# Reordering of the sync queue's expert prefetches: the loads of the scatter index and weight table (`to_i`) in the mixture-of-experts phase

A Trainium2 kernel in raw Bass, reviewed for correctness before it was run.

## The reference

~~~python
import numpy as np
import jax
import jax.numpy as jnp
def _softmax(x, axis=-1):
    return jax.nn.softmax(x, axis=axis)
def _gelu(x):
    return jax.nn.gelu(x, approximate=True)
def _silu(x):
    return jax.nn.silu(x)
def _sigmoid(x):
    return jax.nn.sigmoid(x)
def _layernorm(x, axis=-1, eps=1e-05):
    m = jnp.mean(x, axis=axis, keepdims=True)
    v = jnp.var(x, axis=axis, keepdims=True)
    return (x - m) / jnp.sqrt(v + eps)
def _scatter_add(tgt, idx, src, axis=0):
    return tgt.at[idx].add(src)
def _segment_sum(src, seg, n):
    return jax.ops.segment_sum(src, seg, n)
kernel_name = 'mk_xattn_ffn_d1_seqx_r4_7472c3'
def setup_inputs(seed: int=0):
    np.random.seed(seed)
    _w = jnp.asarray
    def _rec_inputs():
        import jax
        import jax.numpy as jnp
        _rk = jax.random.key(seed)
        x = -0.0003929 + 0.9999 * jax.random.normal(jax.random.fold_in(_rk, 1), (64, 128, 512), jnp.float32)
        _lenS = 128 - jax.random.randint(jax.random.fold_in(_rk, 7), (64,), 0, max(1, 128 // 4) + 1, jnp.int32)
        _lenS2 = 128 - jax.random.randint(jax.random.fold_in(_rk, 8), (64,), 0, max(1, 128 // 4) + 1, jnp.int32)
        _ctx_2048P = jax.random.normal(jax.random.fold_in(_rk, 11), (64, 16, 512), jnp.float32)
        _ctx_2048c = jax.random.dirichlet(jax.random.fold_in(_rk, 511), 0.3 * jnp.ones((16,), jnp.float32), (64, 128))
        _ctx_2048t = jnp.einsum('bsk,bkd->bsd', _ctx_2048c, _ctx_2048P)
        _ctx_2048t = _ctx_2048t * jax.lax.rsqrt(jnp.mean(jnp.square(_ctx_2048t)) + 1e-12) * 0.953939
        ctx_2048 = 4.13588e-05 + 0.999923 * (_ctx_2048t + 0.3 * jax.random.normal(jax.random.fold_in(_rk, 611), (64, 128, 512), jnp.float32))
        return (x, ctx_2048)
    x, ctx_2048 = _rec_inputs()
    def _L0_xattn_setup():
        import jax, jax.numpy as jnp
        import numpy as np
        HIDDEN = 512
        N_HEADS = 16
        N_KV_HEADS = 4
        HEAD_DIM = 128
        EPS = 1e-06
        def rms_norm(x, w, eps=EPS):
            xf = x.astype(jnp.float32)
            var = jnp.mean(xf * xf, axis=-1, keepdims=True)
            return w * (xf * jax.lax.rsqrt(var + eps)).astype(x.dtype)
        key = jax.random.key(seed)
        ks = jax.random.split(key, 8)
        B, S, S_ENC = (4, 512, 256)
        inner = N_HEADS * HEAD_DIM
        kv_dim = N_KV_HEADS * HEAD_DIM
        s = 0.02
        return {'hidden_states': jax.random.normal(ks[0], (B, S, HIDDEN), jnp.float32), 'encoder_hidden_states': jax.random.normal(ks[1], (B, S_ENC, HIDDEN), jnp.float32), 'Wq': jax.random.normal(ks[2], (HIDDEN, inner), jnp.float32) * s, 'Wk': jax.random.normal(ks[3], (HIDDEN, kv_dim), jnp.float32) * s, 'Wv': jax.random.normal(ks[4], (HIDDEN, kv_dim), jnp.float32) * s, 'Wo': jax.random.normal(ks[5], (inner, HIDDEN), jnp.float32) * s, 'q_norm_w': jnp.ones((HEAD_DIM,), jnp.float32), 'k_norm_w': jnp.ones((HEAD_DIM,), jnp.float32)}
    _L0_xattn_all = _L0_xattn_setup()
    _L0_xattn_in = {k: v for k, v in _L0_xattn_all.items() if k in ('Wq', 'Wk', 'Wv', 'Wo', 'q_norm_w', 'k_norm_w')}
    del _L0_xattn_all
    def _L0_ffn_setup():
        import jax, jax.numpy as jnp
        import numpy as np
        import math
        NUM_EXPERTS = 12
        TOP_K = 2
        CAP_FACTOR = 1.25
        key = jax.random.key(seed)
        k0, k1, k2, k3, k4 = jax.random.split(key, 5)
        B, S, H, F = (4, 1024, 512, 64)
        hidden_states = jax.random.normal(k0, (B, S, H), jnp.float32)
        gate_w = jax.random.normal(k1, (NUM_EXPERTS, H), jnp.float32) * 0.02
        w1 = jax.random.normal(k2, (NUM_EXPERTS, F, H), jnp.float32) * 0.02
        w2 = jax.random.normal(k3, (NUM_EXPERTS, H, F), jnp.float32) * 0.02
        w3 = jax.random.normal(k4, (NUM_EXPERTS, F, H), jnp.float32) * 0.02
        return dict(hidden_states=hidden_states, gate_w=gate_w, w1=w1, w2=w2, w3=w3)
    _L0_ffn_all = _L0_ffn_setup()
    _L0_ffn_in = {k: v for k, v in _L0_ffn_all.items() if k in ('gate_w', 'w1', 'w2', 'w3')}
    del _L0_ffn_all
    return {'x': x, 'ctx_2048': ctx_2048, 'L0_xattn_Wq': _L0_xattn_in['Wq'], 'L0_xattn_Wk': _L0_xattn_in['Wk'], 'L0_xattn_Wv': _L0_xattn_in['Wv'], 'L0_xattn_Wo': _L0_xattn_in['Wo'], 'L0_xattn_q_norm_w': _L0_xattn_in['q_norm_w'], 'L0_xattn_k_norm_w': _L0_xattn_in['k_norm_w'], 'L0_ffn_gate_w': _L0_ffn_in['gate_w'], 'L0_ffn_w1': _L0_ffn_in['w1'], 'L0_ffn_w2': _L0_ffn_in['w2'], 'L0_ffn_w3': _L0_ffn_in['w3']}
def reference(x, ctx_2048, L0_xattn_Wq, L0_xattn_Wk, L0_xattn_Wv, L0_xattn_Wo, L0_xattn_q_norm_w, L0_xattn_k_norm_w, L0_ffn_gate_w, L0_ffn_w1, L0_ffn_w2, L0_ffn_w3):
    import jax
    import jax.numpy as jnp
    def _L0_xattn_ref(hidden_states, encoder_hidden_states, Wq, Wk, Wv, Wo, q_norm_w, k_norm_w):
        import jax, jax.numpy as jnp
        import numpy as np
        HIDDEN = 512
        N_HEADS = 16
        N_KV_HEADS = 4
        HEAD_DIM = 128
        EPS = 1e-06
        def rms_norm(x, w, eps=EPS):
            xf = x.astype(jnp.float32)
            var = jnp.mean(xf * xf, axis=-1, keepdims=True)
            return w * (xf * jax.lax.rsqrt(var + eps)).astype(x.dtype)
        B, S, _ = hidden_states.shape
        S_enc = encoder_hidden_states.shape[1]
        groups = N_HEADS // N_KV_HEADS
        scale = 1.0 / HEAD_DIM ** 0.5
        q = (hidden_states @ Wq).reshape(B, S, N_HEADS, HEAD_DIM)
        k = (encoder_hidden_states @ Wk).reshape(B, S_enc, N_KV_HEADS, HEAD_DIM)
        v = (encoder_hidden_states @ Wv).reshape(B, S_enc, N_KV_HEADS, HEAD_DIM)
        q = rms_norm(q, q_norm_w)
        k = rms_norm(k, k_norm_w)
        k = jnp.repeat(k, groups, axis=2)
        v = jnp.repeat(v, groups, axis=2)
        scores = jnp.einsum('bqhd,bkhd->bhqk', q, k) * scale
        probs = jax.nn.softmax(scores, axis=-1)
        out = jnp.einsum('bhqk,bkhd->bqhd', probs, v)
        out = out.reshape(B, S, N_HEADS * HEAD_DIM)
        return out @ Wo
    def _L0_ffn_ref(hidden_states, gate_w, w1, w2, w3):
        import jax, jax.numpy as jnp
        import numpy as np
        import math
        NUM_EXPERTS = 12
        TOP_K = 2
        CAP_FACTOR = 1.25
        B, S, H = hidden_states.shape
        T = B * S
        E = gate_w.shape[0]
        cap = math.ceil(T / E * CAP_FACTOR)
        x = hidden_states.reshape(T, H)
        logits = x @ gate_w.T
        probs = jax.nn.softmax(logits, axis=-1)
        rw, sel = jax.lax.top_k(probs, TOP_K)
        rw = rw / rw.sum(axis=-1, keepdims=True)
        ar_cap = jnp.arange(cap)
        ar_flat = jnp.arange(TOP_K * T, dtype=jnp.int32)
        def per_expert(e, we1, we2, we3):
            mask = sel.T == e
            fm = mask.ravel()
            pos = jnp.cumsum(fm) - 1
            slot_idx = jnp.where(fm & (pos < cap), pos, cap)
            buf = jnp.zeros(cap + 1, jnp.int32).at[slot_idx].set(ar_flat)
            flat = buf[:cap]
            valid = ar_cap < fm.sum()
            tok = flat % T
            slot = flat // T
            xs = x[tok]
            h = jax.nn.silu(xs @ we1.T * (xs @ we3.T)) @ we2.T
            w = jnp.where(valid, rw[tok, slot], 0.0)
            return (tok, h * w[:, None])
        toks, contribs = jax.vmap(per_expert)(jnp.arange(E), w1, w2, w3)
        out = jnp.zeros((T, H), x.dtype).at[toks.ravel()].add(contribs.reshape(-1, H))
        return out.reshape(B, S, H)
    x = x + _L0_xattn_ref(_layernorm(x, axis=-1), ctx_2048, L0_xattn_Wq, L0_xattn_Wk, L0_xattn_Wv, L0_xattn_Wo, L0_xattn_q_norm_w, L0_xattn_k_norm_w)
    x = x + _L0_ffn_ref(_layernorm(x, axis=-1), L0_ffn_gate_w, L0_ffn_w1, L0_ffn_w2, L0_ffn_w3)
    return x
_drawn_inputs = setup_inputs
def setup_inputs(seed=0):
    import zlib
    import numpy as np
    out = dict(_drawn_inputs(seed))
    spreads = {'L0_xattn_q_norm_w': (1.0, 0.6), 'L0_xattn_k_norm_w': (1.0, 0.6)}
    factors = {'L0_ffn_gate_w': 6.026, 'L0_ffn_w1': 5.738, 'L0_ffn_w2': 5.652, 'L0_ffn_w3': 5.732}
    for name, (base, spread) in spreads.items():
        noise = np.random.default_rng([zlib.crc32(name.encode()), seed]).standard_normal(out[name].shape)
        drawn = base * np.exp(spread * noise) if base else spread * noise
        out[name] = jnp.asarray(drawn.astype(out[name].dtype))
    for name, factor in factors.items():
        out[name] = (out[name] * factor).astype(out[name].dtype)
    return out
~~~

## The kernel before

This version passed the check below.

Parts that the change does not touch are left out, as marked.

~~~python
from contextlib import ExitStack
import numpy as np
import concourse.bass as bass
from concourse import mybir
from concourse.alu_op_type import AluOpType as ALU
NB, SEQ, HID = 64, 128, 512
NH, NG, HD = 16, 4, 128
HPG = NH // NG
NC = HID // 128
NU = NB * NG
T = NB * SEQ
E, F = 12, 64
CAP = -(-T * 5 // (4 * E))
NT = -(-CAP // 128)
assert CAP % NT == 0
CP = NT * 128
STRIDE = 2 * CP
LIST1 = E * STRIDE
ROWS = LIST1 + E * CP
BIG = 1 << 20
ATTN_EPS, LN_EPS = 1e-6, 1e-5
LOWEST = float(np.finfo(np.float32).min)
def experts(nc, gt, w13, w2T, out):
    f32, f32r, i32 = mybir.dt.float32, mybir.dt.float32r, mybir.dt.int32
    ACT = mybir.ActivationFunctionType
    wait, wait_apart, sem, pb, ident, ones_b, macc, xn2_d, table_d = (gt[k] for k in (
        "wait", "wait_apart", "sem", "pb", "ident", "ones_b", "macc", "xn2_d", "table_d"))
    with ExitStack() as ctx:
        def sb(name, shape, dt=f32):
            return ctx.enter_context(nc.sbuf_tensor(name, shape, dt))
        tot, first_n = sb("tot", [128, E]), sb("first_n", [128, E], i32)
        w13_s = [sb(f"w13_{i}", [128, NC, 2 * F]) for i in range(2)]
        w2_s = [sb(f"w2_{i}", [2 * F, HID]) for i in range(2)]
        w2_hi, w2_lo, h_parts = sb("w2_hi", [2 * F, HID], f32r), sb("w2_lo", [F, HID], f32r), sb("h_parts", [2 * F, CP], f32r)
        from_i = [sb(f"from_{i}", [128, NT, 2], i32) for i in range(2)]
        to_i = [sb(f"to_{i}", [128, NT, 2], i32) for i in range(2)]
        xg = [sb(f"xg_{i}", [128, NT, HID]) for i in range(2)]
        xgT = sb("xgT", [128, NC, CP])
        h3, g13, eg = (sb(nm, [F, CP]) for nm in ("h3", "g13", "eg"))
        yb = [sb(f"yb_{i}", [128, NT, HID]) for i in range(2)]
        T_B, H_B, Y_B = pb[0:3], pb[3:5], pb[5:8]
        s_tot, s_min, s_n = sem("totals_done"), sem("totals_clipped"), sem("first_n_done")
        d_join = [sem("d_joined_even"), sem("d_joined_odd")]
        d_join0 = [sem("d_joined_0"), sem("d_joined_1")]
        d_w13 = [sem(f"d_w13_{i}") for i in range(2)]
        d_w2 = [sem(f"d_w2_{i}") for i in range(2)]
        d_from = [sem(f"d_from{i}") for i in range(2)]
        d_to = [sem(f"d_to{i}") for i in range(2)]
        d_g = [[sem(f"d_gathered{i}_{t}") for t in range(NT)] for i in range(2)]
        d_add = [sem(f"d_added{i}") for i in range(2)]
        w2_hi_done, w2_lo_done, down_done = sem("w2_hi_done"), sem("w2_lo_done"), sem("down_done")
        xg_used = [sem(f"xg_used{i}") for i in range(2)]
        s_z = sem("xg_zeroed")
        tr_done, ev_done = sem("xg_transposed"), sem("xgT_copied")
        y_done = [sem("y_even"), sem("y_odd")]
        yev_done = [sem("yb_even"), sem("yb_odd")]
        h_done, h3_done, g_done, e_done, dn_done, rc_done, hs_done, hh_done, hl_done = (sem(nm) for nm in (
            "h_done", "h3_copied", "g13_done", "exp_g_done", "den_done", "recip_done", "h_silu_done", "h_hi", "h_lo"))
        block = ctx.enter_context(nc.Block())
        FULL = CAP // NT
        HALF = [(0, 512), (512, CP)]
        CNT = [(NT + 1) // 2, NT // 2]
        PAIRS = E // 2
        def join(eng, e):
            n = eng.value_load(first_n[0:1, e:e + 1], min_val=0, max_val=CAP)
            eng.dma_start(table_d[bass.ds(n + e * STRIDE, CP), :],
                          table_d[LIST1 + e * CP:LIST1 + (e + 1) * CP, :]).then_inc(
                              d_join0[e] if e < 2 else d_join[e % 2], 16)
        @block.sync
        def _(sp):
            def load_w13(j, i):
                sp.dma_start(w13_s[i][:, :, :], w13[2 * j + i]).then_inc(d_w13[i], 16)
            def load_w2(j, i):
                for half in (slice(0, F), slice(F, 2 * F)):
                    sp.dma_start(w2_s[i][half, :], w2T[2 * j + i]).then_inc(d_w2[i], 16)
            def entries(j, i):
                return table_d[bass.ds((2 * j + i) * STRIDE, CAP), :].rearrange("(p t) o -> p t o", t=NT)
            def load_from(j, i):
                sp.dma_start(from_i[i][0:FULL, :, :], entries(j, i)).then_inc(d_from[i], 16)
            def load_to(j, i):
                sp.dma_start(to_i[i][0:FULL, :, :], entries(j, i)).then_inc(d_to[i], 16)
            def ahead_3(j, i):
                n = (j + 1 + i, 1 - i)
                wait_apart(sp, (xg_used[1 - i], j + i + 1))
                load_from(*n)
                wait_apart(sp, (h_done, 2 * (2 * j + i + 2)))
                load_w13(*n)
            def ahead_2(j, i):
                wait_apart(sp, (w2_lo_done, 2 * j + i + 1))
                load_w2(j + 1, i)
                wait_apart(sp, (d_add[i], 16 * NT * (j + 1)))
                load_to(j + 1, i)
            for i in range(2):
                load_w13(0, i)
                load_w2(0, i)
            sp.wait_ge(s_n, 1)
            join(sp, 0)
            join(sp, 2)
            sp.wait_ge(s_z, 4)
            sp.wait_ge(d_join0[0], 16)
            load_from(0, 0)
            join(sp, 4)
            sp.wait_ge(d_join0[1], 16)
            load_from(0, 1)
            for e in range(6, E, 2):
                join(sp, e)
            for i in range(2):
                load_to(0, i)
            for p in range(2):
                sp.wait_ge(d_join[p], 16 * (E // 2 - 1))
            sp.wait_ge(xg_used[0], 1)
            load_from(1, 0)
            sp.wait_ge(h_done, 2)
            load_w13(1, 0)
            with sp.Fori(0, PAIRS - 2) as j:
                for i in range(2):
                    ahead_3(j, i)
                    ahead_2(j, i)
            ahead_3(PAIRS - 2, 0)
            ahead_2(PAIRS - 2, 0)
            ahead_2(PAIRS - 2, 1)
        @block.gpsimd
        def _(pool):
            def gather(j, i):
                wait_apart(pool, (d_from[i], 16 * j + 16), (xg_used[i], j))
                for t in range(NT):
                    nc.gpsimd.indirect_dma_start(
                        out=xg[i][:, t, :], out_offset=None, in_=xn2_d,
                        in_offset=bass.IndirectOffsetOnAxis(ap=from_i[i][:, t, 0:1], axis=0),
                        bounds_check=T - 1, oob_is_err=False).then_inc(d_g[i][t], 16)
            def scatter_add(j, i):
                e = 2 * j + i
                wait_apart(pool, (d_to[i], 16 * j + 16), (d_add[1 - i], 16 * NT * (j + i)))
                for t in range(NT):
                    wait_apart(pool, (yev_done[t % 2], CNT[t % 2] * e + t // 2 + 1))
                    nc.gpsimd.indirect_dma_start(
                        out=out, out_offset=bass.IndirectOffsetOnAxis(ap=to_i[i][:, t, 0:1], axis=0),
                        in_=yb[i][:, t, :], in_offset=None, compute_op=ALU.add).then_inc(d_add[i], 16)
            for tile in from_i + to_i:
                nc.gpsimd.memset(tile[:, :, 1], 0)
                nc.gpsimd.iota(tile[:, :, 0], pattern=[[1, NT]], base=T, channel_multiplier=NT).then_inc(s_z, 1)
            for i in range(2):
                nc.gpsimd.memset(xg[i][:, :, :], 0.0).then_inc(s_z, 1)
            pool.wait_ge(s_z, 6)
            for e in range(3):
                gather(e // 2, e % 2)
            for e in range(2):
                gather((e + 3) // 2, (e + 3) % 2)
                scatter_add(0, e)
            with pool.Fori(1, PAIRS - 2) as j:
                for i in range(2):
                    gather(j + 1 + i, 1 - i)
                    scatter_add(j, i)
            gather(PAIRS - 1, 1)
            for e in range(E - 4, E):
                scatter_add(e // 2, e % 2)
            for i in range(2):
                pool.wait_ge(d_add[i], 16 * NT * PAIRS)
        @block.tensor
        def _(pe):
            def transposes(j, i):
                e = 2 * j + i
                for t in range(NT):
                    pe.wait_ge(d_g[i][t], 16 * (j + 1))
                    wait(pe, ev_done, NT * e + max(0, t - 2))
                    for c in range(NC):
                        tr = nc.tensor.transpose(T_B[t % 3][:, c * 128:(c + 1) * 128],
                                                 xg[i][:, t, c * 128:(c + 1) * 128], ident[:, :])
                    tr.then_inc(tr_done, 1)
            def up(j, i):
                e = 2 * j + i
                pe.wait_ge(tr_done, NT * (e + 1))
                pe.sem_inc(xg_used[i], 1)
                pe.wait_ge(d_w13[i], 16 * (j + 1))
                for k, (lo, hi) in enumerate(HALF):
                    pe.wait_ge(ev_done, NT * e + hi // 128)
                    wait(pe, g_done, 2 * e)
                    for c in range(NC):
                        mm = nc.tensor.matmul(H_B[k][:, 0:hi - lo], w13_s[i][:, c, :], xgT[:, c, lo:hi],
                                              start=(c == 0), stop=(c == NC - 1))
                    mm.then_inc(h_done, 1)
            def down(j, i):
                e = 2 * j + i
                pe.wait_ge(w2_lo_done, e + 1)
                for t in range(NT):
                    p = t % 2
                    if t < 3:
                        for q in range(2):
                            wait(pe, yev_done[q], CNT[q] * e)
                    else:
                        pe.wait_ge(yev_done[1 - p], CNT[1 - p] * e + (t - 3) // 2 + 1)
                    cols = slice(t * 128, (t + 1) * 128)
                    pe.wait_ge(hl_done, 2 * e + (1 if cols.stop <= 512 else 2))
                    nc.tensor.matmul(Y_B[t % 3][:, :], h_parts[:, cols], w2_hi[:, :], start=True, stop=False)
                    nc.tensor.matmul(Y_B[t % 3][:, :], h_parts[0:F, cols], w2_lo[:, :],
                                     start=False, stop=True).then_inc(y_done[p], 1)
                pe.wait_ge(y_done[(NT - 1) % 2], CNT[(NT - 1) % 2] * (e + 1))
                pe.sem_inc(down_done, 1)
            def step(j, i, more=True):
                if more:
                    transposes(j + i, 1 - i)
                    up(j + i, 1 - i)
                down(j, i)
            nc.tensor.matmul(pb[0][:, 0:2 * E], ones_b[:, :], macc[:, :], start=True, stop=True).then_inc(s_tot, 1)
            transposes(0, 0)
            up(0, 0)
            step(0, 0)
            step(0, 1)
            with pe.Fori(1, PAIRS - 1) as j:
                step(j, 0)
                step(j, 1)
            step(PAIRS - 1, 0)
            step(PAIRS - 1, 1, more=False)
        def weigh_outputs(eng, scaled, p, j, i, between=None):
            e = 2 * j + i
            wait(eng, d_to[i], 16 * j + 16)
            wait(eng, d_add[i], 16 * NT * j)
            for n, t in enumerate(range(p, NT, 2)):
                eng.wait_ge(y_done[p], CNT[p] * e + n + 1)
                scaled(yb[i][:, t, :], Y_B[t % 3][:, :], to_i[i][:, t, 1:2].bitcast(f32)).then_inc(yev_done[p], 1)
                if between and n == 1:
                    between()
        @block.scalar
        def _(act):
            def split_h(e, k):
                lo, hi = HALF[k]
                act.wait_ge(hs_done, 2 * e + k + 1)
                wait(act, down_done, e)
                nc.scalar.copy(h_parts[0:F, lo:hi], g13[:, lo:hi]).then_inc(hh_done, 1)
            def first_half(j, i, more=True):
                e = 2 * j + i
                wait(act, h_done, 2 * e)
                for t in range(NT):
                    act.wait_ge(tr_done, NT * e + t + 1)
                    nc.scalar.copy(xgT[:, :, t * 128:(t + 1) * 128],
                                   T_B[t % 3][:, :].rearrange("p (c t) -> p c t", c=NC)).then_inc(ev_done, 1)
                wait(act, g_done, 2 * e)
                for k, (lo, hi) in enumerate(HALF):
                    if more:
                        split_h(e - 1, k)
                    act.wait_ge(h_done, 2 * e + k + 1)
                    nc.scalar.copy(h3[:, lo:hi], H_B[k][F:2 * F, 0:hi - lo]).then_inc(h3_done, 1)
            def split_w2(j, i):
                act.wait_ge(d_w2[i], 32 * (j + 1))
                wait(act, down_done, 2 * j + i)
                nc.scalar.copy(w2_hi[:, :], w2_s[i][:, :]).then_inc(w2_hi_done, 1)
            def exp_g(j, i):
                e = 2 * j + i
                act.wait_ge(g_done, 2 * e + 2)
                wait(act, hs_done, 2 * e)
                nc.scalar.activation(eg[:, :], g13[:, :], ACT.Exp, scale=-1.0).then_inc(e_done, 1)
            def step(j, i, more=True):
                if more:
                    first_half(j + i, 1 - i)
                else:
                    for k in range(2):
                        split_h(2 * j + i, k)
                weigh_outputs(act, lambda o, x, w: nc.scalar.activation(o, x, ACT.Copy, scale=w), 0, j, i,
                              between=(lambda: exp_g(j + i, 1 - i)) if more else None)
                if more:
                    split_w2(j + i, 1 - i)
            act.wait_ge(s_n, 1)
            for e in range(1, E, 2):
                join(act, e)
            first_half(0, 0, more=False)
            exp_g(0, 0)
            split_w2(0, 0)
            step(0, 0)
            step(0, 1)
            with act.Fori(1, PAIRS - 1) as j:
                step(j, 0)
                step(j, 1)
            step(PAIRS - 1, 0)
            step(PAIRS - 1, 1, more=False)
        @block.vector
        def _(dve):
            def products(j, i):
                e = 2 * j + i
                wait(dve, hl_done, 2 * e)
                for k, (lo, hi) in enumerate(HALF):
                    dve.wait_ge(h3_done, 2 * e + k + 1)
                    nc.vector.tensor_tensor(g13[:, lo:hi], H_B[k][0:F, 0:hi - lo], h3[:, lo:hi],
                                            ALU.mult).then_inc(g_done, 1)
            def silu(j, i):
                e = 2 * j + i
                dve.wait_ge(e_done, e + 1)
                nc.vector.tensor_scalar(eg[:, :], eg[:, :], 1.0, None, ALU.add).then_inc(dn_done, 1)
                dve.wait_ge(dn_done, e + 1)
                for k, (lo, hi) in enumerate(HALF):
                    nc.vector.reciprocal(eg[:, lo:hi], eg[:, lo:hi]).then_inc(rc_done, 1)
                    dve.wait_ge(rc_done, 2 * e + k + 1)
                    nc.vector.tensor_tensor(g13[:, lo:hi], g13[:, lo:hi], eg[:, lo:hi], ALU.mult).then_inc(hs_done, 1)
                    if k == 0:
                        dve.wait_ge(w2_hi_done, e + 1)
                        nc.vector.tensor_tensor(w2_lo[:, :], w2_s[i][0:F, :], w2_hi[0:F, :].bitcast(f32),
                                                ALU.subtract).then_inc(w2_lo_done, 1)
                for k, (lo, hi) in enumerate(HALF):
                    dve.wait_ge(hh_done, 2 * e + k + 1)
                    nc.vector.tensor_tensor(h_parts[F:2 * F, lo:hi], g13[:, lo:hi], h_parts[0:F, lo:hi].bitcast(f32),
                                            ALU.subtract).then_inc(hl_done, 1)
            def step(j, i, more=True):
                if more:
                    products(j + i, 1 - i)
                weigh_outputs(dve, lambda o, x, w: nc.vector.tensor_scalar(o, x, w, None, ALU.mult), 1, j, i)
                if more:
                    silu(j + i, 1 - i)
            dve.wait_ge(s_tot, 1)
            nc.vector.tensor_scalar(tot[:, :], pb[0][:, 0:E], float(CAP), None, ALU.min).then_inc(s_min, 1)
            dve.wait_ge(s_min, 1)
            nc.vector.tensor_copy(first_n[:, :], tot[:, :]).then_inc(s_n, 1)
            products(0, 0)
            silu(0, 0)
            step(0, 0)
            step(0, 1)
            with dve.Fori(1, PAIRS - 1) as j:
                step(j, 0)
                step(j, 1)
            step(PAIRS - 1, 0)
            step(PAIRS - 1, 1, more=False)
def build(nc, x, xT, cT, wq, wk, wv, wo, qw, kw, gateT, w13, w2T, out):
    f32, f32r, bf16, i32, u32 = (mybir.dt.float32, mybir.dt.float32r, mybir.dt.bfloat16,
                                 mybir.dt.int32, mybir.dt.uint32)
    ACT = mybir.ActivationFunctionType
    AX = mybir.AxisListType
    xn2_d = nc.dram_tensor("xn2_scratch", (T, HID), f32, kind="Internal").ap()
    table_d = nc.dram_tensor("token_table", (ROWS, 2), i32, kind="Internal").ap()
# ... lines 327 to 333 left out
    def wait_apart(eng, *pairs):
        with ExitStack() as regs:
            values = []
            for s, n in pairs:
# ... lines 338 to 347 left out
    with keep:
        def sem(name):
            return keep.enter_context(nc.semaphore(name))
        def psum(name):
            return keep.enter_context(nc.psum_tensor(name, [128, 512], f32))
        ident = keep.enter_context(nc.sbuf_tensor("ident", [128, 128], f32))
        ones_b = keep.enter_context(nc.sbuf_tensor("ones_b", [128, 128], bf16))
        macc = keep.enter_context(nc.sbuf_tensor("macc", [128, 2 * E], bf16))
        pb = [psum(f"pb{i}") for i in range(8)]
        s_table, s_const = sem("s_table_scattered"), sem("s_const")
        with ExitStack() as ctx:
            def sb(name, shape, dt=f32):
                return ctx.enter_context(nc.sbuf_tensor(name, shape, dt))
# ... lines 361 to 432 left out
            LOTS = ([("k", n) for n in range(NG)] + [("v", n) for n in range(NG)] + [("q", n) for n in range(NH)]
                    + [("o", n) for n in range(NH)])
            NLOT = len(LOTS)
            V_IN, Q_IN = 2 * NG, 2 * NG
            STAGES = (0, 1, 3, 6, 7)
            NST = len(STAGES)
# ... lines 439 to 454 left out
            def _(sp):
# ... lines 456 to 510 left out
                body(1)
                with sp.Fori(2, NB - 1) as b:
                    body(b)
                body(NB - 1, last=True)
# ... lines 515 to 520 left out
            def _(pe):
# ... lines 522 to 530 left out
                PARTS = ((0, 0), (0, 1), (1, 0))
# ... lines 532 to 691 left out
                body(1)
                with pe.Fori(2, NB - 1) as b:
                    body(b)
                body(NB - 1, last=True)
# ... lines 696 to 702 left out
            def _(act):
# ... lines 704 to 816 left out
                body(1)
                with act.Fori(2, NB - 1) as b:
                    body(b)
                body(NB - 1, last=True)
# ... lines 821 to 824 left out
            def _(dve):
# ... lines 826 to 1049 left out
                body(1)
                with dve.Fori(2, NB - 1) as b:
                    body(b)
                body(NB - 1, last=True)
# ... lines 1054 to 1063 left out
            def _(pool):
# ... lines 1065 to 1130 left out
                pool.wait_ge(d_sent, 32)
                with pool.Fori(2, NB - 1) as b:
                    body(b)
                body(NB - 1, last=True)
# ... lines 1135 to 1141 left out
def kernel(x, ctx_2048, L0_xattn_Wq, L0_xattn_Wk, L0_xattn_Wv, L0_xattn_Wo, L0_xattn_q_norm_w,
           L0_xattn_k_norm_w, L0_ffn_gate_w, L0_ffn_w1, L0_ffn_w2, L0_ffn_w3):
    import concourse.bacc as bacc
    from concourse.bass_utils import run_bass_kernel_spmd
    def by_width(a):
# ... lines 1147 to 1162 left out
    aps = {n: nc.dram_tensor(n, a.shape, mybir.dt.from_np(a.dtype), kind="ExternalInput").ap()
           for n, a in arrays.items()}
    out = nc.dram_tensor("out", (T + CP, HID), mybir.dt.float32, kind="ExternalOutput").ap()
# ... lines 1166 to 1169 left out
~~~

## The change

The sync engine runs ahead of the expert pipeline, loading gather lists, weights and scatter lists for later experts. Previously its step for expert e ended by waiting for that expert's scatter-add before reloading `to_i` for expert e+2, which held back the next `load_from`, `load_w13` and `load_w2`. The new `ahead_1` loads the scatter list only one expert ahead, so the step for expert e waits for the scatter of expert e-1, which finishes earlier. The first pair is peeled because experts 0 and 1 already get their scatter lists in the prologue, and the tail is spelled out to match.

~~~diff
--- before.py
+++ after.py
@@ -87,10 +87,11 @@
                 load_w13(*n)
             def ahead_2(j, i):
                 wait_apart(sp, (w2_lo_done, 2 * j + i + 1))
                 load_w2(j + 1, i)
-                wait_apart(sp, (d_add[i], 16 * NT * (j + 1)))
-                load_to(j + 1, i)
+            def ahead_1(j, i):
+                wait_apart(sp, (d_add[1 - i], 16 * NT * (j + i)))
+                load_to(j + i, 1 - i)
             for i in range(2):
                 load_w13(0, i)
                 load_w2(0, i)
             sp.wait_ge(s_n, 1)
@@ -111,15 +112,23 @@
             sp.wait_ge(xg_used[0], 1)
             load_from(1, 0)
             sp.wait_ge(h_done, 2)
             load_w13(1, 0)
-            with sp.Fori(0, PAIRS - 2) as j:
+            for i in range(2):
+                ahead_3(0, i)
+                ahead_2(0, i)
+                if i == 1:
+                    ahead_1(0, i)
+            with sp.Fori(1, PAIRS - 2) as j:
                 for i in range(2):
                     ahead_3(j, i)
                     ahead_2(j, i)
+                    ahead_1(j, i)
             ahead_3(PAIRS - 2, 0)
-            ahead_2(PAIRS - 2, 0)
-            ahead_2(PAIRS - 2, 1)
+            for i in range(2):
+                ahead_2(PAIRS - 2, i)
+                ahead_1(PAIRS - 2, i)
+            ahead_1(PAIRS - 1, 0)
         @block.gpsimd
         def _(pool):
             def gather(j, i):
                 wait_apart(pool, (d_from[i], 16 * j + 16), (xg_used[i], j))
~~~

## The check

The check is the build for the chip, then a run in the instruction-level simulator with its race detector on. The run must end, and the outputs must be finite and agree with the reference within bounds. The ways it can end:

A. it passes
B. a data race: two accesses to the same memory (SBUF, PSUM or DRAM) that nothing orders, a PSUM bank conflict among them
C. a semaphore race: a wait that different increments can meet, or an increment or clear that is not ordered with a wait and can change what the wait sees
D. deadlock or hang: instructions wait on each other for ever, whether the build finds the cycle, the simulator stops, or the run times out
E. NaN or inf turns up in an output or on the way
F. wrong values: finite, but they differ from the reference by more than the check allows
G. a read of memory that was never written or still holds another tile's data, or an access out of bounds
H. the build refuses the kernel: no space, an operand or instruction that the hardware rules do not allow, or a check of the builder such as low-precision accumulation
I. the chip stops the program with an error

## The review, before the run

Sizes: CAP = 854, NT = 7, FULL = 122, PAIRS = 6. One expert's scatter adds 16·7 = 112 to `d_add[i]`. Below, e = 2j + i.

**Coverage of `load_to`.** The prologue loads experts 0 and 1. The peeled pair calls `ahead_1` only for i = 1, which gives `load_to(1, 0)`, expert 2. `sp.Fori(1, PAIRS - 2)` runs j = 1, 2, 3 and loads experts 3 to 8. The tail calls (4,0), (4,1) and (5,0) load 9, 10 and 11. Each expert is loaded once, in order, so `d_to[i]` reaches 16j+16 exactly as the three waiters expect. Skipping `ahead_1(0, 0)` is right, since it would load expert 1 twice.

**Coverage of the other loads.** `ahead_3` still runs for e = 0..8 and `ahead_2` for e = 0..9, as before. `load_w2` ends at expert 11, and `load_from` and `load_w13` end at (5,1).

**Reuse of `to_i`.** `load_to(J, I)` still follows `d_add[I] >= 112·J`, with J = j+i and I = 1-i. That value means the previous scatter from this buffer has landed. That scatter waited on `yev_done` of both parities, so the ScalarE and VectorE reads of column 1 are finished too. The same chain puts every earlier `d_to[I]` wait before the next increment.

**`d_add` waits.** The next increments of `d_add[1-i]` come from scatter e+1, which needs the `d_to` that SP issues after this wait. No later increment can satisfy the wait early.

**Ordering that the old wait gave by accident.** SP may now issue `load_from`, `load_w13` and `load_w2` before scatter e is done, so each must stand on its own wait.
- `from_i`: the `xg_used[1 - i]` wait follows `tr_done`, which follows `d_g`, so the gather that read the list is complete.
- `w13_s`: `h_done >= 2(e+2)` means both halves of `up(e+1)` have finished.
- `w2_s`: `w2_lo_done >= e+1` follows `w2_hi_done`, so both readers are done.
- - `d_from`, `d_w13` and `d_w2`: the same chains include the consumer's wait, so the loads of two experts never share a count in flight.

**Deadlock: the place deserving least trust.** The scatter list now arrives later in SP's order, behind `ahead_3(e)` and `ahead_2(e)`.
- `ahead_3(e)` needs `up(e+1)`. PE reaches it after `down(e-1)`, which needs `weigh_outputs` of e-1. That needs `d_to` of e-1, issued in `ahead_1` of e-2 or the prologue.
- `ahead_2(e)` needs `silu(e)`, which VectorE runs after weighing e-1. It also needs `split_w2(e)`, whose weights came from `ahead_2(e-2)` or the prologue.
- `ahead_1(e)` needs scatter e-1. The pool issues `gather(e+2)` first, from the list loaded in `ahead_3(e-1)`. Scatter e-1 needs `d_to` of e-1 and scatter e-2. Nothing here needs `d_to` of e+1.
- First trips: `ahead_1(0, 1)` waits for `d_add[0] >= 112`. Scatter 0 stands behind gather 3, whose list came from `ahead_3(0, 0)`. `ahead_3(1, 0)` needs `up(3)`, which needs outputs 1 weighed using the prologue list.
- Tail: gather 11 uses the list from `ahead_3(4, 0)`. Then scatters 8, 9, 10 and 11 use lists from (3,1), (4,0), (4,1) and (5,0). `ahead_1(5, 0)` waits for `d_add[1] >= 560`, which is scatter 9. No cycle.

**Build.** The loop expression `16 * NT * (j + i)` is already used by the pool's `scatter_add`. `wait_apart` already takes plain integers in the pool prologue and the old tail. Dynamic loads per loop trip are unchanged, and all offsets stay within the table.

**Data.** All joins are awaited before any `ahead_*` call, and `table_d` is not written after that. The initial fill and the 122-row loads are untouched. Arithmetic, dtypes, PSUM banks and scatter order do not change.

Chances: A 94%, B 1.5%, C 1.5%, D 1.5%, E 0.2%, F 0.5%, G 0.3%, H 0.4%, I 0.1%.

Forecast: A.

## The result

The version passed the check.

## Which parts matter

Each of these was run through the same check:

- the change without its part at lines 115 to 115 (from `with sp.Fori(0, PAIRS - 2) as j:`) of the kernel before: failed with a data race ("RaceCondition: Single-core race (core 0) / WRITE(to_1) without proper synchronization with prior op WRITE(to_1) that updates d_to1 to 16, but this WRITE only waited on d_to1 >= 0. Both are SDMA packets (numbered per (queue, engine) ring, over the whole run, in the order their producers registered them): prior is packets on HWDGE queue of SP (qSPDynamicHW) engines 0,1 (#444 on engine 0); current is packets on HWDGE queue of SP (qSPDynamicHW) engines 0,1 (#451 on engine 0): same ring (engine 0), but no packet from #444 up to (not including) #451 carries DM")
- the change without its part at lines 119 to 121 (from `ahead_3(PAIRS - 2, 0)`) of the kernel before: deadlocked ("DeadlockException: Deadlock detected! / simulate(): machine quiescent with 5 timeline(s) still parked — deadlock: /   core 0 I-3878: parked on SemWait { wait: SyncWait { sync_type: semaphore, id: 209, ant_name: Some("d_to1"), wait_mode: sem_ge_reg, wait_value: None, wait_reg: Some("Pool_wait_d_to1_3870") }, receive_overhead_ns: 8 }")

## Why

The change moves the reload of `to_i` from "two experts ahead, after this expert's scatter" to "one expert ahead, after the previous expert's scatter". It holds because each expert's list is still loaded exactly once, each load waits for the last user of its buffer, and no earlier wait on the sync queue needs the load behind it. Below, e = 2j + i, and one expert adds 16·7 = 112 to `d_add[i]`.

**The start of the series.** The prologue already issues `load_to(0, i)` for experts 0 and 1. The peeled pair guards its call with `if i == 1:`, so the first new load is `load_to(1, 0)`, expert 2. The run without the part at line 115 shows that the loop cannot start at j = 0 with `ahead_1` unguarded. With `sp.Fori(0, PAIRS - 2)` kept, trip j = 0, i = 0 would call `ahead_1(0, 0)`. Its wait is `d_add[1] >= 16 * NT * 0`, which is no wait, and it issues `load_to(0, 1)` on top of the prologue's load. The tool reported exactly that: "WRITE(to_1) without proper synchronization with prior op WRITE(to_1) that updates d_to1 to 16, but this WRITE only waited on d_to1 >= 0". Both writes are on the same HWDGE queue, and that did not order them. The extra 16 on `d_to1` would also put every later count one load early; the run stopped before that could show.

**The end of the series.** The loop, j = 1 to 3, loads experts 3 to 8. The tail calls with (4,0), (4,1) and (5,0) load 9, 10 and 11. The run without the part at lines 119 to 121 hung with a wait on `d_to1`.
- In code order, the waiter is the pool in `scatter_add`, at `wait_apart(pool, (d_to[i], 16 * j + 16), ...)`.
- The holder would be a `load_to` on the sync queue, and that version has no further one for that buffer. It is a missing increment, not a cycle.
- The quoted range does not settle whether the loop's `ahead_1(j, i)` left with the tail. If it did, the first missing list is expert 3's; if not, expert 9's. Both use `to_i[1]`.
- The register wait `Pool_wait_d_to1_3870` fits expert 3 more directly, because scatter 3 is inside `pool.Fori`, while scatter 9 is called with plain integers. `wait_apart` is partly left out, so this stays open.

**Reuse of the buffer.** `wait_apart(sp, (d_add[1 - i], 16 * NT * (j + i)))` precedes `load_to(j + i, 1 - i)`. The count covers all j + i earlier scatters from that buffer. The last of them waited for `yev_done` of both parities, so ScalarE and VectorE had read column 1. Writing `j` for `j + i` would ask one scatter too few when i = 1, and the load could overwrite a list still in use (not run).

**Loads that lost the old wait.** `load_from`, `load_w13` and `load_w2` may now go out before scatter e ends. Each has its own wait: `xg_used[1 - i]`, `h_done` and `w2_lo_done`, each reached only after the buffer's last reader. The passing run with the race detector on agrees.

**Progress.** `ahead_1` for e waits for scatter e-1. That needs lists up to e-1 and, where there is one, gather e+2, whose list came from `ahead_3` for e-1. None needs the list for e+1.

The evidence does not say whether the change saves time.

## On a chip

The pass shows one simulated run, while on a chip the two SDMA engines that carry each 122-row list (the tool message names engines 0 and 1) finish independently. The Trainium skill's "DMA: Bandwidth & Descriptors" says that only the full 16 means all data landed and that two DMAs in flight on one semaphore can satisfy a wait early; by the code, only one load per `d_to[i]` is in flight at a time. Nothing shown measures the new order on a chip, in timing or in values.

## The review in hindsight

The forecast was right. The step that decided it was the listing of `load_to` calls by expert: prologue 0 and 1, peeled pair 2, loop 3 to 8, tail 9 to 11, "Each expert is loaded once, in order". Both runs with a part left out break that list, one by loading an expert twice and one by leaving experts out.

The remark "Skipping `ahead_1(0, 0)` is right, since it would load expert 1 twice" named the first of them in advance. It stopped at the doubled load; the zero wait that turns it into a race follows from putting j = 0, i = 0 into `16 * NT * (j + i)`.

The review gave least trust to a cyclic deadlock. Of the two runs shown, one failed at a first trip with an unwanted load, and the hang in the other was a missing load. That is a matter of emphasis, since the review had checked the whole series of loads with numbers.

## What to carry to other kernels

When a prefetch changes how far ahead it runs, list which item each call loads, over the prologue, the first trip, the loop and the tail, and check that each item appears exactly once. Put the first trip's numbers into the reuse wait: a threshold of zero orders nothing, and here a second load on the same queue was reported as a race. A load missing from the series can leave a consumer waiting for a count that no instruction will supply, as on `d_to1` here, so count increments up to the last consumer.
